# A change to a kernel

A Trainium2 kernel in raw Bass. Each change is traced through the code before it is run; then its result is given, and at the end why.

## The inputs

From the reference program:

~~~python
kernel_name = 'mk_adj_preln_d1_adj_256_e1df86'
_drawn_inputs = setup_inputs
def setup_inputs(seed: int = 0):
    np.random.seed(seed)
    _w = jnp.asarray
    def _rec_inputs():
        import jax
        import jax.numpy as jnp
        _gk = jax.random.key(seed)
        x = -0.0005207 + 1.001 * jax.random.normal(jax.random.fold_in(_gk, 1), (4096, 256), jnp.float32)
        _a = jax.random.bernoulli(jax.random.fold_in(_gk, 2), 0.00195312, (4096, 4096))
        _a = jnp.logical_or(_a, jnp.eye(4096, dtype=bool))
        _af = _a.astype(jnp.float32)
        _af = _af * jax.random.uniform(jax.random.fold_in(_gk, 3), (4096, 4096), jnp.float32, 0.05, 1)
        adj = _af
        return x, adj
    x, adj = _rec_inputs()
    def _L0_gnn_setup():
        import jax, jax.numpy as jnp
        import numpy as np
        D_IN = 256
        D_ATTN = 64
        STEPS = 2
        TOP_P = 0.9
        TAU = 1.0
        LN_EPS = 1e-05
        N_NODES = 8192
        def _top_p_attention(X, W1, W2, W3):
            q = X @ W1.T @ W2.T
            k = X @ W3.T
            logits = q @ k.T / TAU
            probs = jax.nn.softmax(logits, axis=-1)
            idx = jnp.argsort(-probs, axis=-1)
            sp = jnp.take_along_axis(probs, idx, axis=-1)
            cs = jnp.cumsum(sp, axis=-1)
            keep_sorted = cs - sp < TOP_P
            rows = jnp.arange(probs.shape[0])[:, None]
            mask = jnp.zeros(probs.shape, dtype=bool).at[rows, idx].set(keep_sorted)
            A = probs * mask
            return A / jnp.maximum(A.sum(-1, keepdims=True), 1e-12)
        key = jax.random.key(seed)
        ks = jax.random.split(key, 8)
        N, d, da, steps = (N_NODES, D_IN, D_ATTN, STEPS)
        X = jax.random.normal(ks[0], (N, d), dtype=jnp.float32)
        S = jax.random.uniform(ks[1], (N, N), dtype=jnp.float32)
        W1 = jax.random.normal(ks[2], (da, d), dtype=jnp.float32) / np.sqrt(d)
        W2 = jax.random.normal(ks[3], (da, da), dtype=jnp.float32) / np.sqrt(da)
        W3 = jax.random.normal(ks[4], (da, d), dtype=jnp.float32) / np.sqrt(d)
        U1 = jax.random.normal(ks[5], (steps, d, d), dtype=jnp.float32) / np.sqrt(d)
        U2 = jax.random.normal(ks[6], (steps, d, d), dtype=jnp.float32) / np.sqrt(d)
        ln_g = jnp.ones((d,), dtype=jnp.float32)
        ln_b = jnp.zeros((d,), dtype=jnp.float32)
        return {'X': X, 'S': S, 'W1': W1, 'W2': W2, 'W3': W3, 'U1': U1, 'U2': U2, 'ln_g': ln_g, 'ln_b': ln_b}
    _L0_gnn_all = _L0_gnn_setup()
    _L0_gnn_in = {k: v for k, v in _L0_gnn_all.items() if k in ('W1', 'W2', 'W3', 'U1', 'U2', 'ln_g', 'ln_b', )}
    del _L0_gnn_all
    return {
        "x": x,
        "adj": adj,
        "L0_gnn_W1": _L0_gnn_in["W1"],
        "L0_gnn_W2": _L0_gnn_in["W2"],
        "L0_gnn_W3": _L0_gnn_in["W3"],
        "L0_gnn_U1": _L0_gnn_in["U1"],
        "L0_gnn_U2": _L0_gnn_in["U2"],
        "L0_gnn_ln_g": _L0_gnn_in["ln_g"],
        "L0_gnn_ln_b": _L0_gnn_in["ln_b"],
    }
def setup_inputs(seed=0):
    import zlib
    import numpy as np
    out = dict(_drawn_inputs(seed))
    spreads = {'L0_gnn_ln_g': (1.0, 0.2), 'L0_gnn_ln_b': (0.0, 0.1)}
    factors = {}
    for name, (base, spread) in spreads.items():
        noise = np.random.default_rng([zlib.crc32(name.encode()), seed]).standard_normal(out[name].shape)
        drawn = base * np.exp(spread * noise) if base else spread * noise
        out[name] = jnp.asarray(drawn.astype(out[name].dtype))
    for name, factor in factors.items():
        out[name] = (out[name] * factor).astype(out[name].dtype)
    return out
~~~

## The kernel

This version passes the check below. Parts that the changes do not touch are left out, as marked.

~~~python
from contextlib import ExitStack
import math
import concourse.bass as bass
from concourse import mybir
from concourse.alu_op_type import AluOpType as ALU
ACT = mybir.ActivationFunctionType
AX = mybir.AxisListType.X
F32 = mybir.dt.float32
F32R = mybir.dt.float32r
I32 = mybir.dt.int32
U8 = mybir.dt.uint8
P = 128
# ... lines 13 to 19 left out
QP = 0.135
# ... lines 21 to 33 left out
def adj_preln_kernel(nc, x_d, adj_d, w1_d, w2t_d, w3t_d, u1t_d, u2t_d, g_d, b_d, out_d):
    NT, _, D = x_d.shape
    N = NT * P
    STEPS = 2
    A = w1_d.shape[0]
    KT = D // P
    LC = 1024
    NLC = N // LC
    NPC = 8
    PJ = NT // NPC
    RING = 6
    PARTS = 4
    PT = NT // PARTS
    GR = 4
    NG = NT // GR
    W = D + 1
    HALF = N // 2
    CH = NT // 2
    ZR = 8
    assert D == 256 and A == 64 and NT == 32 and NLC == 4
    with ExitStack() as ctx:
        def sb(name, shape, dt=F32):
            return ctx.enter_context(nc.sbuf_tensor(name, shape, dt))
        def sem(name):
            return ctx.enter_context(nc.semaphore(name))
        def scratch(name, shape, dt=F32):
            return nc.dram_tensor(name, shape, dt, kind="Internal").ap()
        q_s = scratch("q_s", (STEPS, NT, P, 2, P))
# ... lines 62 to 70 stand in the diff
        AT = sb("AT", [P, N])
        adj = sb("adj", [P, RING, PJ * P])
        sink = sb("sink", [P, N], U8)
        qt = sb("qt", [P, 2, 2, P], F32R)
        ident = sb("ident", [P, P])
        wkq = sb("wkq", [P, 2, KT, P])
        gb = wkq[:, :, :, :].rearrange("p a k n -> p a (k n)")
        zf = sb("zf", [P, ZR, D])
# ... lines 79 to 86 stand in the diff
        y_t = sb("y_t", [P, D])
        kq_t = sb("kq_t", [P, 3, P], F32R)
        cand = sb("cand", [P, CANDS])
        order = sb("order", [P, 1 + DEPTH])
        before = sb("before", [P, 1 + DEPTH])
        spare = sb("spare", [P, DEPTH])
        flag_a = sb("flag_a", [P, 32])
# ... lines 94 to 119 left out
        rs = sb("rs", [P, NT])
        mv = sb("mv", [P, NT, 2])
        rstd = sb("rstd", [P, NT])
        nmr = sb("nmr", [P, NT])
# ... lines 124 to 128 left out
        try_bits = sb("try_bits", [P, 1], I32)
        one_bit = sb("one_bit", [P, 1], I32)
        anyi = sb("anyi", [P, 1], I32)
        psL = ctx.enter_context(nc.psum_tensor("psL", [P, 2, LC], F32))
        psP = ctx.enter_context(nc.psum_tensor("psP", [P, 2, 512], F32))
        psR = ctx.enter_context(nc.psum_tensor("psR", [P, 512], F32))
        psA = ctx.enter_context(nc.psum_tensor("psA", [P, 512], F32))
# ... lines 136 to 142 stand in the diff
        u_in = sem("u_in")
        k_in = sem("k_in")
        v_in = sem("v_in")
# ... lines 146 to 151 stand in the diff
        at_in = [[sem(f"at_in{h}{i}") for i in range(2)] for h in range(2)]
        ident_zero = sem("ident_zero")
        ident_ready = sem("ident_ready")
        norm_ready = sem("norm_ready")
        h_ready = sem("h_ready")
        fold_psum = sem("fold_psum")
        fold_ready = sem("fold_ready")
        first_xt_psum = sem("first_xt_psum")
        first_xt = sem("first_xt")
        first_kq_psum = sem("first_kq_psum")
# ... lines 162 to 168 left out
        sums_ready = [sem(f"sums_ready{i}") for i in range(3)]
        fracs_ready = [sem(f"fracs_ready{i}") for i in range(3)]
        powers_ready = [sem(f"powers_ready{i}") for i in range(3)]
        step_ready = [sem(f"step_ready{i}") for i in range(2)]
        thr_ready = sem("thr_ready")
        flag_ready = sem("flag_ready")
        turned = sem("turned")
# ... lines 176 to 183 stand in the diff
        xt_ready = sem("xt_ready")
        post_psum = sem("post_psum")
        v_ready = sem("v_ready")
        y0_ready = sem("y0_ready")
        hi_ready = sem("hi_ready")
        z_ready = sem("z_ready")
        kq_ready = sem("kq_ready")
        h_done = sem("h_done")
        stats_ready = sem("stats_ready")
        root_ready = sem("root_ready")
        y_ready = sem("y_ready")
        q_stored = sem("q_stored")
        kq_stored = sem("kq_stored")
        v_stored = sem("v_stored")
        z_stored = sem("z_stored")
        out_stored = sem("out_stored")
# ... lines 200 to 205 stand in the diff
            return slice(g * GR * P, (g + 1) * GR * P)
        FIRST_BODY, LAST_BODY = -3, NT + 1
        def tile(t):
# ... lines 209 to 234 stand in the diff
        row_of = {}
        count = 0
        for n in range(STEPS):
            for b in range(FIRST_BODY, LAST_BODY + 1):
                first_piece[n, b] = count
                at_row_end = count + sum(places(n, b)[:2])
                if sum(places(n, b)[:2]) and at_row_end % NPC == 0:
                    row_of[n, b] = at_row_end // NPC - 1
                count += sum(places(n, b))
        PIECES = count
        assert PIECES == 2 * NT * NPC and len(row_of) == 2 * NT
# ... lines 246 to 254 stand in the diff
        def _(sp):
            sp.dma_start(wkq[:, 0, :, 0:A], w3t_d.rearrange("(k p) a -> p k a", p=P)).then_inc(weights_in, 16)
            sp.dma_start(wkq[:, 0, :, A:P], w3t_d.rearrange("(k p) a -> p k a", p=P)).then_inc(weights_in, 16)
            sp.dma_start(x_t[0:A, 0:D], w1_d[:, :]).then_inc(weights_in, 16)
# ... lines 259 to 265 stand in the diff
                    sp.dma_start(u[:, :, s * D:(s + 1) * D], u_d[s].rearrange("(k p) n -> p k n", p=P)).then_inc(u_in, 16)
            issued = 0
            def pieces(limit):
                nonlocal issued
                while issued < min(limit, PIECES):
                    g, i = divmod(issued, NPC)
                    if issued >= RING:
                        sp.wait_ge(adj_used, issued - RING + 1)
                    sp.dma_start(adj[:, issued % RING, :],
                                 adj_d[g % NT, :, i * PJ * P:(i + 1) * PJ * P]).then_inc(adj_in[issued % RING], 16)
                    issued += 1
# ... lines 277 to 283 stand in the diff
            def load_q(n, t):
                G = n * NT + t
                if t >= 2:
                    sp.wait_ge(logits_ready, NLC * (G - 1))
                sp.dma_start(qt[:, t % 2, :, :].bitcast(F32), q_s[n, t]).then_inc(q_in[t % 2], 16)
            def load_k(t0, t1):
                sp.dma_start(K2[:, t0 * P:t1 * P].bitcast(F32).rearrange("p (t n) -> p t n", t=t1 - t0),
                             k_s[t0:t1].rearrange("t p n -> p t n")).then_inc(k_in, 16)
            def store_turned(G, h):
# ... lines 293 to 295 left out
                for b in range(4):
                    sp.dma_start(t_s[G % 2, h, :, :, :, b, :].rearrange("c a j x -> c (a j) x"),
                                 M[32 * b:32 * b + 32, h * HALF:(h + 1) * HALF].rearrange("c (j x) -> c j x", x=64)
                                 ).then_inc(m_stored[h], 16)
            def load_turned(G, h):
# ... lines 301 to 303 left out
                for a in range(4):
                    sp.dma_start(AT[32 * a:32 * a + 32, h * HALF:(h + 1) * HALF],
                                 t_s[G % 2, h, :, a].rearrange("c j b x -> c (j b x)")).then_inc(at_in[h][G % 2], 16)
            def body(n, b):
# ... lines 308 to 317 left out
                    load_turned(G - 1, 1)
                pieces(first_piece[n, b] + RING)
                if n == 1 and b == -3:
                    sp.wait_ge(kq_stored, 32 * NT)
                    load_q(1, 0)
                    load_k(NT - 2, NT)
                    load_q(1, 1)
# ... lines 325 to 330 stand in the diff
                    sp.dma_start(z_s[t], z_t[:]).then_inc(z_stored, 16)
                    sp.wait_ge(kq_ready, t + 1)
                    sp.dma_start(k_s[t], kq_t[:, 0, :].bitcast(F32)).then_inc(kq_stored, 16)
# ... lines 334 to 352 stand in the diff
                    sp.dma_start(x_t[:], x_d[0]).then_inc(xt_in, 16)
                if n == 1 and b >= -2 and tile(b + 6):
                    t = b + 6
                    sp.wait_ge(z_stored, 16 * (t + 1))
                    if t >= ZR:
                        sp.wait_ge(h_done, t - ZR + 1)
                    sp.dma_start(zf[:, t % ZR, :], z_s[t]).then_inc(z_in[t % ZR], 16)
# ... lines 360 to 369 left out
            sp.wait_ge(kq_stored, 32 * NT)
        @block.gpsimd
        def _(pool):
            V = nc.gpsimd
            V.memset(ident[:], 0.0).then_inc(ident_zero, 1)
            pool.wait_ge(ident_zero, 1)
            V.affine_select(out=ident[:], in_=ident[:], compare_op=ALU.not_equal, fill=1.0, base=0,
# ... lines 377 to 382 left out
            def fractions(n, t, role):
# ... lines 384 to 387 left out
                V.tensor_scalar(w_count, ssum[p], 0.5, N / 2 - margin, ALU.mult, ALU.add)
                settle()
                V.tensor_scalar(frac[p][:, 0:3:2], frac[p][:, 0:3:2], 0.5, 1.0, ALU.add, ALU.mult)
# ... lines 391 to 394 left out
                V.tensor_scalar(frac[p][:, 1:2], frac[p][:, 3:4], -1.0, 1.0, ALU.mult, ALU.add).then_inc(fracs_ready[role], 1)
            def update(n, t, role):
# ... lines 397 to 404 left out
                V.tensor_scalar(w_step, w_z1, -quantile_of(TOP_P) * math.sqrt(0.5 * RELAX), spread[p], ALU.add, ALU.mult)
# ... lines 406 to 408 left out
                V.tensor_scalar(w_mass, w_step, 1.0, thr[p], ALU.add, ALU.mult)
                settle()
                if role != LAST:
                    V.tensor_scalar(thr[p], w_step, 1.0, w_mass, ALU.add, ALU.mult).then_inc(step_ready[role], 1)
                else:
                    V.tensor_scalar(thr[p], w_step, 1.0, w_mass, ALU.add, ALU.mult)
                    settle()
                    V.tensor_scalar(thr[p], thr[p], w_few, None, ALU.add).then_inc(thr_ready, 1)
            def normalise(t):
# ... lines 418 to 422 left out
                x, y, w = nmr[:, 0:1], rstd[:, 0:1], tmpn[:, 0:1]
                for i in range(NEWTON):
# ... lines 425 to 428 left out
                    V.tensor_scalar(w, w, -0.5, 1.5, ALU.mult, ALU.add)
# ... lines 430 to 432 left out
                V.tensor_scalar(y_t[:], z_t[:], mv[:, 0, 0:1], rstd[:, 0:1], ALU.subtract, ALU.mult).then_inc(root_ready, 1)
                settle()
                pool.wait_ge(xt_in, 16 * (t + 1))
                V.tensor_tensor(x_t[:], x_t[:], gb[:, 1, :], ALU.add)
                V.tensor_tensor(y_t[:], y_t[:], gb[:, 0, :], ALU.mult)
                settle()
                V.tensor_tensor(y_t[:], y_t[:], x_t[:], ALU.add).then_inc(y_ready, 1)
# ... lines 440 to 455 left out
        def _(pe):
            pe.wait_ge(ident_ready, 1)
            pe.wait_ge(weights_in, 80)
            for k in range(KT):
                last = nc.tensor.matmul(psA[:, k * P:(k + 1) * P], x_t[0:A, k * P:(k + 1) * P], y_t[0:A, 0:P],
                                        start=True, stop=True)
            last.then_inc(fold_psum, 1)
            pe.wait_ge(fold_ready, 1)
            def first_transposes(g):
                pe.wait_ge(h_ready, GR * (g + 1))
                if g >= 2:
                    pe.wait_ge(first_xt, g - 1)
                for k in range(KT):
                    for j in range(GR):
                        last = nc.tensor.transpose(first_xt_ps[g % 2][:, (k * GR + j) * P:(k * GR + j + 1) * P],
                                                   XA[:, g * GR + j, k * P:(k + 1) * P], ident[:])
                last.then_inc(first_xt_psum, 1)
            first_transposes(0)
            for g in range(NG):
                if g + 1 < NG:
                    first_transposes(g + 1)
                pe.wait_ge(first_xt, g + 1)
                if g >= 2:
# ... lines 479 to 486 stand in the diff
                j = NLC * (n * NT + t) + c
                if j >= 2:
                    pe.wait_ge(logits_taken, j - 1)
                for h in range(LC // 512):
                    lo = c * LC + h * 512
                    o = psL[:, c % 2, h * 512:(h + 1) * 512]
                    nc.tensor.matmul(o, qt[:, t % 2, 0, :], K2[:, lo:lo + 512], start=True, stop=False)
                    last = nc.tensor.matmul(o, qt[:, t % 2, 1, :], K2[:, lo:lo + 512], start=False, stop=True)
                last.then_inc(logits_ready, 1)
# ... lines 496 to 515 stand in the diff
                G = n * NT + t
                pe.wait_ge(at_in[h][G % 2], 64 * (G // 2 + 1))
                if h == 0:
                    if n == 0 and t > 0:
                        pe.wait_ge(mixed_ready, t)
                    elif n == 1 and t == 0:
                        pe.wait_ge(v_in, 16)
                    elif n == 1:
                        pe.wait_ge(h_done, t)
                for j in range(CH):
                    jt = h * CH + j
                    last = nc.tensor.matmul(psA[:, 0:D], lhs[:, h, j // 2, j % 2], XA[:, jt, 0:D],
# ... lines 528 to 567 stand in the diff
                if tile(b + 2):
                    logits(n, b + 2, 2)
                    logits(n, b + 2, 3)
                adjacency(j, a[0])
# ... lines 572 to 577 stand in the diff
                    if n == 0 and b == -3:
                        pe.wait_ge(first_lo, NG)
                    if n == 1 and b == -3:
                        pe.wait_ge(k_in, 32)
                    pe.wait_ge(q_in[(b + 3) % 2], 16 * (n * NT // 2 + (b + 3) // 2 + 1))
                    logits(n, b + 3, 0)
                    logits(n, b + 3, 1)
# ... lines 585 to 587 left out
                if n == 0 and has_event(b):
                    turn_posts(b)
            for n in range(STEPS):
                for b in range(FIRST_BODY, LAST_BODY + 1):
                    body(n, b)
        @block.scalar
        def _(act):
# ... lines 595 to 601 stand in the diff
            for g in range(NG):
                act.wait_ge(first_kq_psum, g + 1)
                nc.scalar.copy(K2[:, group(g)], first_k_ps[g % 2])
                nc.scalar.copy(M[:, group(g)].bitcast(F32R), first_q_ps[g % 2]).then_inc(first_hi, 1)
                for i in range((g + 3) * GR, min((g + 4) * GR, NT)):
                    normed(i)
            def relu_sum(n, t, role):
# ... lines 609 to 615 left out
                nc.scalar.activation(sink[:], E[G % 3][:], ACT.Relu, bias=thr[p], scale=-1.0, accum_out=rsum[p])
            def sign_sum(n, t, role):
# ... lines 618 to 620 left out
                nc.scalar.activation(sink[:], E[G % 3][:], ACT.Sign, bias=thr[p], scale=-1.0,
                                     accum_out=ssum[p]).then_inc(sums_ready[role], 1)
            def powers(n, t, role):
# ... lines 624 to 626 left out
                nc.scalar.activation(power[p], frac[p].bitcast(I32), ACT.Exp, bias=pbias,
                                     scale=QP * math.log(2) / 2 ** 23).then_inc(powers_ready[role], 1)
            def body(n, b):
# ... lines 630 to 634 left out
                if tile(b):
                    sign_sum(n, b, LAST)
                if n == 0 and tile(b - 2):
                    act.wait_ge(attn_read, 2 * (G - 1))
                    act.wait_ge(al_ready, G - 1)
                    nc.scalar.activation(xa_t[:], psA[:, 0:D], ACT.Copy, scale=al[(G - 2) % 4]).then_inc(mixed_ready, 1)
# ... lines 641 to 652 stand in the diff
                    sign_sum(n, b + 1, MID)
                if tile(b + 2):
                    q = (G + 2) % 4
                    act.wait_ge(rowmax_ready, G + 3)
                    nc.scalar.activation(E[(G + 2) % 3][:], E[(G + 2) % 3][:], ACT.Exp, bias=negmax[q], scale=-1.0,
                                         accum_out=total[q]).then_inc(exp_ready, 1)
                if tile(b + 1):
                    powers(n, b + 1, MID)
                if tile(b + 2):
# ... lines 662 to 682 stand in the diff
        @block.vector
        def _(v):
            V = nc.vector
            def fence():
                v.drain()
            def rsqrt_guess(y, x):
                V.tensor_scalar(y.bitcast(I32), x.bitcast(I32), -0.5, float(0x5F3759DF), ALU.mult, ALU.add)
            def rsqrt(y, x, w):
                rsqrt_guess(y, x)
                for _ in range(NEWTON):
# ... lines 693 to 695 left out
                    V.scalar_tensor_tensor(w, w, -0.5, x, ALU.mult, ALU.mult)
                    fence()
                    V.scalar_tensor_tensor(y, w, 1.5, y, ALU.add, ALU.mult)
                fence()
            V.memset(one, 1.0)
            V.memset(pbias, -127.0 * QP * math.log(2) - math.log(QS) + 0.5 * math.log(0.5 * RELAX))
# ... lines 702 to 714 stand in the diff
                fence()
                V.tensor_scalar(nmr[:, ts], mv[:, ts, 1], LN_EPS, None, ALU.add)
                fence()
                rsqrt(rstd[:, ts], nmr[:, ts], tmpn[:, ts])
# ... lines 719 to 732 stand in the diff
            V.tensor_copy(wkq[:, 1, :, :].rearrange("p k n -> p (k n)"), psA[:, 0:KT * P]).then_inc(fold_ready, 1)
            first_norm(1)
            take_xt(0)
            for g in range(NG):
                if g % 2 == 0 and g // 2 + 2 < PARTS:
                    first_norm(g // 2 + 2)
                if g + 1 < NG:
                    take_xt(g + 1)
                low_parts(g)
            def guess(n, t):
# ... lines 743 to 745 left out
                V.tensor_scalar(tt, total[p], b, None, ALU.add)
                V.reciprocal(rtotal[p], total[p])
                fence()
                V.reciprocal(hh, tt)
# ... lines 750 to 752 left out
            def advance(p):
                V.tensor_scalar(hh, dd, 0.5, 1.0, ALU.mult, ALU.add)
# ... lines 755 to 759 left out
            def list_below(G, half):
                e, p = E[G % 3], G % 4
                c = slice(half * HALF, (half + 1) * HALF)
                V.scalar_tensor_tensor(M[:, c], e[:, c], thr[p], e[:, c], ALU.is_le, ALU.mult,
                                       accum_out=below2 if half else below)
            def segments(s0, s1):
                for s in range(s0, s1):
                    w = N // SEGS
                    V.max(cand[:, 8 * s:8 * s + 8], M[:, s * w:(s + 1) * w])
# ... lines 769 to 778 left out
            def smallest_kept(p):
                V.tensor_tensor_scan(before[:], order[:], order[:], 0.0, ALU.add, ALU.max)
# ... lines 781 to 786 left out
                V.scalar_tensor_tensor(bad, before[:, DEPTH - 1:DEPTH], target[p], bad, ALU.is_lt, ALU.add)
# ... lines 788 to 791 left out
                V.scalar_tensor_tensor(bad, estar, top8, bad, ALU.is_le, ALU.add)
# ... lines 793 to 821 left out
            def keep(G, least, half):
                e = E[G % 3]
# ... lines 824 to 826 left out
            def refine(G):
                p = G % 4
                fence()
                V.scalar_tensor_tensor(gm, thr[p], MARGIN, order[:, 0:1], ALU.mult, ALU.add)
                fence()
                V.tensor_scalar(gm, gm, rtotal[p], -TOP_P, ALU.mult, ALU.add)
# ... lines 833 to 842 left out
            def by_bits(G):
                e, p = E[G % 3], G % 4
                V.memset(lo_bits[:], 0)
                V.memset(one_bit[:], 1 << 29)
                with v.Fori(0, 30) as _:
# ... lines 848 to 851 left out
                    V.scalar_tensor_tensor(M[:], e[:], try_bits[:].bitcast(F32), e[:], ALU.is_ge, ALU.mult,
# ... lines 853 to 860 left out
            def drop_ties(G):
                e, p = E[G % 3], G % 4
                V.tensor_scalar(M[:], e[:], res, None, ALU.is_equal)
                V.tensor_scalar(ylim, res, 1e-37, None, ALU.max)
                V.tensor_tensor(gab, kept[0][p], kept[1][p], ALU.add)
                fence()
                V.tensor_tensor_scan(M[:], M[:], M[:], 0.0, ALU.add, ALU.max)
                V.reciprocal(ylim, ylim)
                V.tensor_tensor(gab, target[p], gab, ALU.subtract)
                fence()
                V.scalar_tensor_tensor(gab, M[:, N - 1:N], res, gab, ALU.mult, ALU.add)
# ... lines 872 to 874 left out
                V.tensor_scalar(ylim, ylim, 1.0, None, ALU.add)
                fence()
                V.scalar_tensor_tensor(M[:], M[:], ylim, e[:], ALU.is_ge, ALU.mult)
                fence()
                V.scalar_tensor_tensor(e[:], M[:], res, e[:], ALU.not_equal, ALU.mult, accum_out=kept[0][p])
                V.memset(kept[1][p], 0.0)
            def drop_few(G):
                e, p = E[G % 3], G % 4
# ... lines 883 to 887 left out
            def drop_last(G):
                V.tensor_scalar(spare[:], cand[:, 0:DEPTH], estar, None, ALU.is_ge, ALU.add, accum_out=gab)
# ... lines 890 to 894 left out
                V.scalar_tensor_tensor(openr, order[:, DEPTH:1 + DEPTH], estar, take, ALU.is_ge, ALU.add)
# ... lines 896 to 919 left out
                with v.Else():
                    v.nop()
                v.nop()
            turned_to = M[:, :].rearrange("p (h a i r j) -> p h i j a r", h=2, a=4, i=CH // 2, j=2)
            def turn(G, h):
                V.transpose(turned_to[:, h], E[G % 3][:, h * HALF:(h + 1) * HALF].rearrange(
# ... lines 926 to 934 stand in the diff
                out = n == 1 and tile(b - 2)
                if tile(b - 1) or out:
                    fence()
                if tile(b - 1):
                    turn(G - 1, 0)
                if out:
# ... lines 941 to 943 left out
                    V.scalar_tensor_tensor(z_t[:], psA[:, 0:D], al[(G - 2) % 4], zf[:, (b - 2) % ZR, :], ALU.mult,
                                           ALU.add).then_inc(h_done, 1)
# ... lines 946 to 948 left out
                if out:
                    V.bn_stats(stats[:], z_t[:])
                if tile(b + 2):
                    take_logits(n, b + 2, 1)
                if tile(b - 1):
                    turn(G - 1, 1)
                    V.scalar_tensor_tensor(al0, kept[0][(G - 1) % 4], kept[1][(G - 1) % 4], rtotal[(G - 1) % 4],
                                           ALU.add, ALU.mult)
# ... lines 957 to 966 left out
                if out:
                    V.tensor_scalar(nmr[:, 0:1], mv[:, 0, 1:2], LN_EPS, None, ALU.add)
                if tile(b - 1):
                    V.reciprocal(al0, al0)
# ... lines 971 to 973 left out
                if out:
                    V.tensor_scalar(rstd[:, 0:1].bitcast(I32), nmr[:, 0:1].bitcast(I32), -0.5, float(0x5F3759DF),
                                    ALU.mult, ALU.add).then_inc(stats_ready, 1)
                if tile(b - 1):
                    V.tensor_tensor(al[(G - 1) % 4], al0, rtotal[(G - 1) % 4], ALU.mult).then_inc(al_ready, 1)
                if tile(b):
                    if G > 0:
                        v.wait_ge(m_stored[0], 64 * G)
                    else:
                        v.wait_ge(q_stored, 32 * NG)
                    v.wait_ge(thr_ready, G + 1)
                    list_below(G, 0)
                    fence()
                    segments(0, SEGS // 2)
# ... lines 988 to 996 stand in the diff
                    list_below(G, 1)
                    fence()
                    above(G)
                    segments(SEGS // 2, SEGS)
                if r is not None and r >= NT:
                    f = zf[:, (r - NT) % ZR, :]
                    v.wait_ge(adj_used, NPC * (r + 1))
                    v.wait_ge(z_in[(r - NT) % ZR], 16 * ((r - NT) // ZR + 1))
                    V.scalar_tensor_tensor(f, psR[:, 0:D], rs[:, r - NT:r - NT + 1], f, ALU.mult, ALU.add).then_inc(f_done, 1)
                if tile(b):
                    fence()
                    rounds()
# ... lines 1009 to 1015 stand in the diff
                    v.wait_ge(hi_ready, b - 1)
                    V.tensor_tensor(kq_t[A:P, 0, :], ps_kq[A:P, 0:P], kq_t[A:P, 0, :].bitcast(F32), ALU.subtract)
                    V.tensor_tensor(kq_t[:, 2, :], ps_kq[:, P:2 * P], kq_t[:, 1, :].bitcast(F32),
                                    ALU.subtract).then_inc(kq_ready, 1)
                if tile(b):
                    V.scalar_tensor_tensor(ekeep, bad, 0.0, estar, ALU.is_equal, ALU.mult)
                    V.scalar_tensor_tensor(flag_a[:, 0:1], bad, OPEN, tie, ALU.mult, ALU.add)
# ... lines 1023 to 1069 left out
~~~

## The check

Each version is built for the chip and then run in the instruction-level simulator with its race detector on. The run must end, and the outputs must be finite and agree with the reference within bounds. A version can fail by a data race, a semaphore race, a deadlock, NaN or inf, wrong values, a read of memory that it has not written, or a refusal by the build. The simulator fills memory that was never written with NaN and refuses most reads of bytes that still belong to an earlier tile.

## Change 1, to the kernel above

~~~diff
--- before.py
+++ after.py
@@ -62,9 +62,11 @@
         k_s = scratch("k_s", (NT, P, P))
         v_s = scratch("v_s", (NT, P, D))
         z_s = scratch("z_s", (NT, P, D))
+        x1_s = scratch("x1_s", (NT, P, D))
+        y0_s = scratch("y0_s", (NT, P, D))
         t_s = scratch("t_s", (2, 2, P // 4, 4, CH // 2, 4, 64))
-        XA = sb("XA", [P, NT, W])
-        XB = sb("XB", [P, NT, D])
+        XA = sb("XA", [P, NT, D])
+        XB = sb("XB", [P, NT, W])
         K2 = sb("K2", [P, N], F32R)
         E = [sb(f"E{i}", [P, N]) for i in range(3)]
         M = sb("M", [P, N])
@@ -79,8 +81,8 @@
         u1 = zf[:, 0:4, :].rearrange("p (k a) n -> p k (a n)", k=KT)
         u2 = zf[:, 4:8, :].rearrange("p (k a) n -> p k (a n)", k=KT)
         xa_t = sb("xa_t", [P, D])
-        y1_t = sb("y1_t", [P, D])
-        xT = sb("xT", [P, 6, P])
+        y0_t = sb("y0_t", [P, D])
+        xT = sb("xT", [P, KT, P])
         v_t = sb("v_t", [P, D])
         z_t = sb("z_t", [P, D])
         x_t = sb("x_t", [P, D])
@@ -136,7 +138,6 @@
         psP_all = psP[:, :, :].rearrange("p a n -> p (a n)")
         ps_z = psP[:, 0, 0:D]
         ps_v = psP[:, 0, D:2 * D]
-        ps_y0 = psP[:, 1, 0:D]
         ps_kq = psP[:, 1, D:2 * D]
         x_in = [sem(f"x_in{i}") for i in range(PARTS)]
         weights_in = sem("weights_in")
@@ -146,6 +147,8 @@
         gb_in = sem("gb_in")
         q_in = [sem(f"q_in{i}") for i in range(2)]
         z_in = [sem(f"z_in{i}") for i in range(ZR)]
+        x1_in = [sem(f"x1_in{i}") for i in range(4)]
+        y0_in = [sem(f"y0_in{i}") for i in range(4)]
         xt_in = sem("xt_in")
         adj_in = [sem(f"adj_in{i}") for i in range(RING)]
         m_stored = [sem(f"m_stored{h}") for h in range(2)]
@@ -176,8 +179,10 @@
         al_ready = sem("al_ready")
         attn_read = sem("attn_read")
         adj_used = sem("adj_used")
-        scales_ready = sem("scales_ready")
-        adj_taken = sem("adj_taken")
+        x1_psum = sem("x1_psum")
+        x1_taken = sem("x1_taken")
+        x1_stored = [sem(f"x1_stored{i}") for i in range(4)]
+        y0_stored = sem("y0_stored")
         f_done = sem("f_done")
         mixed_ready = sem("mixed_ready")
         xt_psum = sem("xt_psum")
@@ -200,6 +205,13 @@
         ctx.enter_context(nc.allow_non_contiguous_dma(reason="rows of 512 bytes and more"))
         block = ctx.enter_context(nc.Block())
         first_xt_ps = [psL[:, 0, :], psP_all]
+        first_xt_at = [AT[:, g * KT * GR * P:(g + 1) * KT * GR * P] for g in range(4)] + [
+            E[2][:, g * KT * GR * P:(g + 1) * KT * GR * P] for g in range(4)]
+        X1_ORDER = list(range(NT // 2, NT)) + list(range(NT // 2))
+        X1_TILES = {-2: 12, -1: 14, 0: 6}
+        X1_EARLY = {-2: 2, -1: 2, 0: 4}
+        x1_ps = [psP[:, 0, :], psP[:, 1, :], psR[:, :], psA[:, :]]
+        x1_stage = [xa_t, y0_t, v_t, z_t]
         first_k_ps = [psL[:, 1, 0:512], psR[:, :]]
         first_q_ps = [psL[:, 1, 512:1024], psA[:, :]]
         def group(g):
@@ -209,26 +221,22 @@
             return 0 <= t < NT
         def places(n, b):
             if n == 0:
-                if b < -2 or b == NT + 1:
+                if b < 0 or b == NT + 1:
                     return (0, 0, 0, 0)
-                if b == -2:
+                if b == 0:
                     return (0, 0, 2, 2)
-                if b < NT - 2:
+                if b < NT:
                     return (2, 2, 2, 2)
-                if b == NT - 2:
-                    return (2, 2, 0, 0)
-                if b == NT - 1:
-                    return (0, 0, 2, 2)
                 return (2, 2, 0, 0)
-            if b == -3:
-                return (4, 0, 0, 0)
-            if b < 0:
+            if b == -2:
+                return (0, 8, 2, 2)
+            if b == -1:
                 return (0, 4, 2, 2)
             if b == 0:
                 return (0, 4, 2, 0)
-            if b < NT - 4:
+            if 0 < b < NT - 3:
                 return (3, 3, 2, 0)
-            if b == NT - 4:
+            if b == NT - 3:
                 return (3, 3, 0, 0)
             return (0, 0, 0, 0)
         first_piece = {}
@@ -246,9 +254,16 @@
         def row(n, b):
             return row_of.get((n, b))
         def event(b):
-            return b + 1
+            return b - 1
         def has_event(b):
-            return -1 <= b <= NT
+            return tile(b - 1)
+        x1_first = {}
+        for b in sorted(X1_TILES):
+            x1_first[b] = sum(X1_TILES[c] for c in X1_TILES if c < b)
+        def x1_tiles(n, b):
+            if n > 0 or b not in X1_TILES:
+                return range(0)
+            return range(x1_first[b], x1_first[b] + X1_TILES[b])
         def tiles_before(b):
             return min(max(b - 1, 0), NT)
         @block.sync
@@ -259,7 +274,7 @@
             sp.dma_start(y_t[0:A, 0:A], w2t_d[:, :]).then_inc(weights_in, 16)
             sp.dma_start(y_t[0:A, A:P], w2t_d[:, :]).then_inc(weights_in, 16)
             for i in range(PARTS):
-                sp.dma_start(XB[:, i * PT:(i + 1) * PT, :],
+                sp.dma_start(XB[:, i * PT:(i + 1) * PT, 0:D],
                              x_d[i * PT:(i + 1) * PT].rearrange("t p d -> p t d")).then_inc(x_in[i], 16)
             for u, u_d in ((u1, u1t_d), (u2, u2t_d)):
                 for s in range(STEPS):
@@ -277,7 +292,7 @@
             pieces(RING)
             for g in range(NG):
                 sp.wait_ge(first_lo, g + 1)
-                for part, hold in ((0, M), (1, E[2])):
+                for part, hold in ((0, M), (1, E[1])):
                     sp.dma_start(q_s[0, g * GR:(g + 1) * GR, :, part, :].rearrange("t p n -> p t n"),
                                  hold[:, group(g)].rearrange("p (t n) -> p t n", t=GR)).then_inc(q_stored, 16)
             sp.wait_ge(q_stored, 32 * NG)
@@ -325,6 +340,22 @@
                 pieces(first_piece[n, b] + RING + sum(places(n, b)[:2]))
                 if b >= -2 and tile(b + 4):
                     load_q(n, b + 4)
+                for i in x1_tiles(n, b):
+                    sp.wait_ge(x1_taken, i + 1)
+                    sp.dma_start(x1_s[X1_ORDER[i]], x1_stage[i % 4][:]).then_inc(x1_stored[i % 4], 16)
+                if n == 0 and b == 0:
+                    for i in range(4):
+                        sp.wait_ge(x1_stored[i], 4 * NT)
+                    for r in range(3):
+                        sp.dma_start(zf[:, r, :], x1_s[r]).then_inc(x1_in[r], 16)
+                if n == 0 and b > 0 and tile(b + 2):
+                    r = b + 2
+                    if r >= 4:
+                        sp.wait_ge(y0_ready, r - 3)
+                    sp.dma_start(zf[:, r % 4, :], x1_s[r]).then_inc(x1_in[r % 4], 16)
+                if n == 0 and row(n, b) is not None:
+                    sp.wait_ge(y0_ready, row(n, b) + 1)
+                    sp.dma_start(y0_s[row(n, b)], y0_t[:]).then_inc(y0_stored, 16)
                 if n == 0 and tile(b - 2):
                     t = b - 2
                     sp.wait_ge(z_ready, t + 1)
@@ -334,19 +365,22 @@
                     sp.dma_start(q_s[1, t], kq_t[:, 1:3, :].bitcast(F32)).then_inc(kq_stored, 16)
                     sp.wait_ge(v_ready, t + 1)
                     sp.dma_start(v_s[t], v_t[:]).then_inc(v_stored, 16)
-                if n == 0 and b == NT - 1:
-                    sp.wait_ge(post_psum, event(NT - 2) + 1)
-                    sp.wait_ge(z_stored, 16 * 4)
-                    for t in range(4):
-                        sp.dma_start(zf[:, t, :], z_s[t]).then_inc(z_in[t % ZR], 16)
                 if n == 0 and b == NT:
                     sp.wait_ge(logits_ready, NLC * NT)
                     sp.wait_ge(kq_stored, 32 * (NT - 2))
                     load_k(0, NT - 2)
+                    sp.wait_ge(z_stored, 16 * 4)
+                    for t in range(4):
+                        sp.dma_start(zf[:, t, :], z_s[t]).then_inc(z_in[t % ZR], 16)
+                    sp.wait_ge(adj_used, NPC * NT)
+                    sp.wait_ge(y0_stored, 16 * NT)
+                    for i in range(4):
+                        sp.dma_start(XB[:, i * PT:(i + 1) * PT, 0:D],
+                                     y0_s[i * PT:(i + 1) * PT].rearrange("t p d -> p t d")).then_inc(y0_in[i], 16)
                 if n == 1 and b == -3:
                     sp.wait_ge(v_stored, 16 * NT)
                     sp.wait_ge(attn_read, 2 * NT)
-                    sp.dma_start(XA[:, :, 0:D], v_s.rearrange("t p d -> p t d")).then_inc(v_in, 16)
+                    sp.dma_start(XA[:, :, :], v_s.rearrange("t p d -> p t d")).then_inc(v_in, 16)
                     sp.wait_ge(post_psum, event(NT) + 1)
                     sp.dma_start(gb[:, 0, :], g_d[:, :]).then_inc(gb_in, 16)
                     sp.dma_start(gb[:, 1, :], b_d[:, :]).then_inc(gb_in, 16)
@@ -479,8 +513,7 @@
                     pe.wait_ge(first_lo, g - 1)
                 for w, o in ((0, first_k_ps[g % 2]), (1, first_q_ps[g % 2])):
                     for k in range(KT):
-                        a0 = (g % 2 * KT + k) * GR * P
-                        last = nc.tensor.matmul(o, wkq[:, w, k, :], AT[:, a0:a0 + GR * P],
+                        last = nc.tensor.matmul(o, wkq[:, w, k, :], first_xt_at[g][:, k * GR * P:(k + 1) * GR * P],
                                                 start=(k == 0), stop=(k == KT - 1))
                 last.then_inc(first_kq_psum, 1)
             def logits(n, t, c):
@@ -496,20 +529,22 @@
             def adjacency(first, number):
                 for j in range(first, first + number):
                     g, i = divmod(j, NPC)
-                    X_adj, w = (XA, W) if g < NT else (XB, D)
+                    w = W if g < NT else D
+                    if g == NT and i % 2 == 0:
+                        pe.wait_ge(y0_in[i // 2], 16)
                     if i == 0:
-                        if g == NT:
-                            pe.wait_ge(y0_ready, NT)
-                        if 0 < g <= NT:
-                            pe.wait_ge(adj_taken, g)
-                        elif g > NT:
+                        if g == 0:
+                            pe.wait_ge(x1_taken, NT)
+                        elif g <= NT:
+                            pe.wait_ge(y0_ready, g)
+                        else:
                             pe.wait_ge(f_done, g - NT)
-                        nc.tensor.matmul(psR[:, 0:w], ident[:], X_adj[:, g % NT, :], start=True, stop=False)
+                        nc.tensor.matmul(psR[:, 0:w], ident[:], XB[:, g % NT, 0:w], start=True, stop=False)
                     pe.wait_ge(adj_in[j % RING], 16 * (j // RING + 1))
                     for k in range(PJ):
                         jt = i * PJ + k
                         last = nc.tensor.matmul(psR[:, 0:w], adj[:, j % RING, k * P:(k + 1) * P],
-                                                X_adj[:, jt, :], start=False, stop=(jt == NT - 1))
+                                                XB[:, jt, 0:w], start=False, stop=(jt == NT - 1))
                     last.then_inc(adj_used, 1)
             lhs = AT[:, :].rearrange("p (h i m j) -> p h i j m", h=2, i=CH // 2, j=2)
             def attention(n, t, h):
@@ -528,40 +563,34 @@
                                             start=(jt == 0), stop=(jt == NT - 1))
                 last.then_inc(attn_read, 1)
             def turn_posts(b):
-                if b > -1:
+                if b > 1:
                     pe.wait_ge(v_ready, tiles_before(b))
-                    pe.wait_ge(y0_ready, min(b + 1, NT))
                     pe.wait_ge(kq_ready, tiles_before(b))
                     pe.wait_ge(z_ready, tiles_before(b))
-                src = []
-                if tile(b - 1):
-                    pe.wait_ge(mixed_ready, b)
-                    src += [(0, xa_t[:, 0:P]), (1, xa_t[:, P:D])]
-                r = row(0, b)
-                if r is not None and r < NT:
-                    pe.wait_ge(adj_taken, r + 1)
-                    src += [(2, y1_t[:, 0:P]), (3, y1_t[:, P:D]), (4, XA[:, r, 0:P]), (5, XA[:, r, P:D])]
-                for i, s in src:
-                    last = nc.tensor.transpose(psP_all[:, i * P:(i + 1) * P], s, ident[:])
+                pe.wait_ge(mixed_ready, b)
+                for i in range(KT):
+                    last = nc.tensor.transpose(psP_all[:, i * P:(i + 1) * P], xa_t[:, i * P:(i + 1) * P], ident[:])
                 last.then_inc(xt_psum, 1)
             def project(b):
                 pe.wait_ge(xt_ready, event(b) + 1)
-                if b == -1:
+                for k in range(KT):
+                    last = nc.tensor.matmul(psP[:, 0, :], xT[:, k, :], u2[:, k, :], start=(k == 0), stop=(k == KT - 1))
+                for w in range(2):
+                    for k in range(KT):
+                        last = nc.tensor.matmul(ps_kq[:, w * P:(w + 1) * P], wkq[:, w, k, :], xT[:, k, :],
+                                                start=(k == 0), stop=(k == KT - 1))
+                last.then_inc(post_psum, 1)
+            def product(i):
+                t = X1_ORDER[i]
+                if i == 0:
                     pe.wait_ge(u_in, 64)
-                if tile(b - 1):
-                    for k in range(KT):
-                        last = nc.tensor.matmul(psP[:, 0, :], xT[:, k, :], u2[:, k, :], start=(k == 0), stop=(k == KT - 1))
-                    for w in range(2):
-                        for k in range(KT):
-                            last = nc.tensor.matmul(ps_kq[:, w * P:(w + 1) * P], wkq[:, w, k, :], xT[:, k, :],
-                                                    start=(k == 0), stop=(k == KT - 1))
-                r = row(0, b)
-                if r is not None and r < NT:
-                    for s in range(2):
-                        for k in range(KT):
-                            last = nc.tensor.matmul(ps_y0, xT[:, (4 if s == 0 else 2) + k, :], u1[:, k, s * D:(s + 1) * D],
-                                                    start=(s + k == 0), stop=(s + k == KT))
-                last.then_inc(post_psum, 1)
+                if i >= 4:
+                    pe.wait_ge(x1_taken, i - 3)
+                for k in range(KT):
+                    a0 = (k * GR + t % GR) * P
+                    last = nc.tensor.matmul(x1_ps[i % 4], first_xt_at[t // GR][:, a0:a0 + P], u1[:, k, :],
+                                            start=(k == 0), stop=(k == KT - 1))
+                last.then_inc(x1_psum, 1)
             def body(n, b):
                 j = first_piece[n, b]
                 a = places(n, b)
@@ -572,6 +601,8 @@
                 adjacency(j + a[0], a[1])
                 if n == 0 and has_event(b - 1):
                     project(b - 1)
+                for i in x1_tiles(n, b):
+                    product(i)
                 if tile(b - 1):
                     attention(n, b - 1, 0)
                 if tile(b + 3):
@@ -595,7 +626,7 @@
             def normed(i):
                 if i % PT == 0:
                     act.wait_ge(norm_ready, i // PT + 1)
-                nc.scalar.activation(XA[:, i, 0:D], XB[:, i, :], ACT.Relu, bias=nmr[:, i:i + 1],
+                nc.scalar.activation(XA[:, i, :], XB[:, i, 0:D], ACT.Relu, bias=nmr[:, i:i + 1],
                                      scale=rstd[:, i:i + 1]).then_inc(h_ready, 1)
             for i in range(3 * GR):
                 normed(i)
@@ -641,12 +672,8 @@
                 if tile(b + 1):
                     relu_sum(n, b + 1, MID)
                 if n == 0 and has_event(b - 1):
-                    r = row(0, b - 1)
                     act.wait_ge(xt_psum, event(b - 1) + 1)
-                    lo = 0 if tile(b - 2) else 2
-                    hi = 6 if r is not None and r < NT else 2
-                    nc.scalar.copy(xT[:, lo:hi, :].rearrange("p k n -> p (k n)"),
-                                   psP_all[:, lo * P:hi * P]).then_inc(xt_ready, 1)
+                    nc.scalar.copy(xT[:, :, :].rearrange("p k n -> p (k n)"), psP_all[:, 0:D]).then_inc(xt_ready, 1)
                 if tile(b):
                     powers(n, b, LAST)
                 if tile(b + 1):
@@ -662,21 +689,15 @@
                     relu_sum(n, b + 2, FIRST)
                     sign_sum(n, b + 2, FIRST)
                 if n == 0 and has_event(b - 1):
-                    r = row(0, b - 1)
                     act.wait_ge(post_psum, event(b - 1) + 1)
-                    if tile(b - 2):
-                        if b - 2 > 0:
-                            act.wait_ge(kq_stored, 32 * (b - 2))
-                        nc.scalar.copy(kq_t[:, 0:2, :].rearrange("p a n -> p (a n)"), ps_kq).then_inc(hi_ready, 1)
-                        if b - 2 > 0:
-                            act.wait_ge(v_stored, 16 * (b - 2))
-                        nc.scalar.copy(v_t[:], ps_v).then_inc(v_ready, 1)
-                    if r is not None and r < NT:
-                        nc.scalar.copy(XB[:, r, :], ps_y0).then_inc(y0_ready, 1)
-                r = row(n, b)
-                if r is not None and r < NT:
-                    act.wait_ge(scales_ready, r + 1)
-                    nc.scalar.activation(y1_t[:], psR[:, 0:D], ACT.Copy, scale=rs[:, r:r + 1]).then_inc(adj_taken, 1)
+                    if b - 2 > 0:
+                        act.wait_ge(kq_stored, 32 * (b - 2))
+                    nc.scalar.copy(kq_t[:, 0:2, :].rearrange("p a n -> p (a n)"), ps_kq).then_inc(hi_ready, 1)
+                    if b - 2 > 0:
+                        act.wait_ge(v_stored, 16 * (b - 2))
+                    else:
+                        act.wait_ge(x1_stored[2], 4 * NT)
+                    nc.scalar.copy(v_t[:], ps_v).then_inc(v_ready, 1)
             for n in range(STEPS):
                 for b in range(FIRST_BODY, LAST_BODY + 1):
                     body(n, b)
@@ -702,13 +723,13 @@
             V.memset(flag_a[:], 0.0)
             for i in range(8):
                 V.memset(ramp[:, i:i + 1], float(i))
-            V.memset(XA[:, :, D:W], 1.0)
-            row_stats = AT[:, 2 * KT * GR * P:2 * KT * GR * P + 6 * NT].rearrange("p (t s) -> p t s", s=6)
+            V.memset(XB[:, :, D:W], 1.0)
+            row_stats = E[0][:, 0:6 * NT].rearrange("p (t s) -> p t s", s=6)
             def first_norm(i):
                 ts = slice(i * PT, (i + 1) * PT)
                 v.wait_ge(x_in[i], 16)
                 for j in range(i * PT, (i + 1) * PT):
-                    V.bn_stats(row_stats[:, j, :], XB[:, j, :])
+                    V.bn_stats(row_stats[:, j, :], XB[:, j, 0:D])
                 fence()
                 for j in range(i * PT, (i + 1) * PT):
                     V.bn_aggr(mv[:, j, :], row_stats[:, j, :])
@@ -719,14 +740,11 @@
                 V.scalar_tensor_tensor(nmr[:, ts], mv[:, ts, 0], -1.0, rstd[:, ts], ALU.mult, ALU.mult).then_inc(norm_ready, 1)
             def take_xt(g):
                 v.wait_ge(first_xt_psum, g + 1)
-                if g >= 2:
-                    v.wait_ge(first_kq_psum, g - 1)
-                a0 = g % 2 * KT * GR * P
-                V.tensor_copy(AT[:, a0:a0 + KT * GR * P], first_xt_ps[g % 2]).then_inc(first_xt, 1)
+                V.tensor_copy(first_xt_at[g], first_xt_ps[g % 2]).then_inc(first_xt, 1)
             def low_parts(g):
                 v.wait_ge(first_hi, g + 1)
                 V.tensor_tensor(K2[A:P, group(g)], first_k_ps[g % 2][A:P, :], K2[A:P, group(g)].bitcast(F32), ALU.subtract)
-                V.tensor_tensor(E[2][:, group(g)].bitcast(F32R), first_q_ps[g % 2], M[:, group(g)],
+                V.tensor_tensor(E[1][:, group(g)].bitcast(F32R), first_q_ps[g % 2], M[:, group(g)],
                                 ALU.subtract).then_inc(first_lo, 1)
             first_norm(0)
             v.wait_ge(fold_psum, 1)
@@ -926,9 +944,20 @@
                     "p (i j a r) -> p i j a r", i=CH // 2, j=2, a=4)).then_inc(turned, 1)
             def take_logits(n, t, c):
                 G = n * NT + t
+                if G == 1 and c == 0:
+                    v.wait_ge(q_stored, 32 * NG)
+                if G == 2 and c == 0:
+                    v.wait_ge(x1_psum, NT // 2)
                 v.wait_ge(logits_ready, NLC * G + c + 1)
                 V.tensor_scalar(E[G % 3][:, c * LC:(c + 1) * LC], psL[:, c % 2, :], -1.0, None, ALU.mult, ALU.min,
                                 accum_out=cmin[G % 4][:, c:c + 1]).then_inc(logits_taken, 1)
+            def take_product(i):
+                t = X1_ORDER[i]
+                v.wait_ge(x1_psum, i + 1)
+                V.tensor_copy(XB[:, t, 0:D], x1_ps[i % 4][:, D:2 * D])
+                if i >= 4:
+                    v.wait_ge(x1_stored[i % 4], 16 * (i // 4))
+                V.tensor_copy(x1_stage[i % 4][:], x1_ps[i % 4][:, 0:D]).then_inc(x1_taken, 1)
             def body(n, b):
                 G = n * NT + b
                 p = G % 4
@@ -988,9 +1017,22 @@
                 r = row(n, b)
                 if r is not None and r < NT:
                     v.wait_ge(adj_used, NPC * (r + 1))
-                    V.reciprocal(rs[:, r:r + 1], psR[:, D:W]).then_inc(scales_ready, 1)
+                    V.reciprocal(rs[:, r:r + 1], psR[:, D:W])
+                early = X1_EARLY[b] if x1_tiles(n, b) else 0
+                for i in x1_tiles(n, b)[:early]:
+                    take_product(i)
                 if tile(b + 2):
                     guess(n, b + 2)
+                for i in x1_tiles(n, b)[early:]:
+                    take_product(i)
+                if r is not None and r < NT:
+                    if not tile(b + 2):
+                        fence()
+                    v.wait_ge(x1_in[r % 4], 16 * (r // 4 + 1))
+                    if r > 0:
+                        v.wait_ge(y0_stored, 16 * r)
+                    V.scalar_tensor_tensor(y0_t[:], psR[:, 0:D], rs[:, r:r + 1], zf[:, r % 4, :], ALU.mult,
+                                           ALU.add).then_inc(y0_ready, 1)
                 if tile(b):
                     if G > 0:
                         v.wait_ge(m_stored[1], 64 * G)
@@ -1009,7 +1051,6 @@
                     smallest_kept(p)
                 if n == 0 and tile(b - 2):
                     v.wait_ge(v_ready, b - 1)
-                    v.wait_ge(y0_ready, min(b + 1, NT))
                     if b - 2 > 0:
                         v.wait_ge(z_stored, 16 * (b - 2))
                     V.tensor_tensor(z_t[:], ps_z, XA[:, b - 2, 0:D], ALU.add).then_inc(z_ready, 1)
~~~

### Trace

1. Hunks in order.
 - Scratch: `x1_s` and `y0_s` are added. `XA` becomes [P,NT,D] and `XB` [P,NT,W].
 - SBUF: `y1_t` becomes `y0_t`; `xT` shrinks from 6 to KT blocks.
 - `ps_y0` goes. Semaphores `x1_in`, `y0_in`, `x1_psum`, `x1_taken`, `x1_stored`, `y0_stored` come; `scales_ready` and `adj_taken` go.
 - `first_xt_at` spreads the transposed h over all of AT and E[2]. `x1_ps` uses psP 0/1, psR, psA; `x1_stage` uses xa_t, y0_t, v_t, z_t.
 - `places`, `event` and `has_event` are rescheduled.
 - SP: low q parts come from E[1]; x1 is stored and reloaded into zf; y0 is stored and reloaded into XB; the z loads move.
 - PE: `product` is new; `adjacency` uses XB only; `turn_posts` and `project` lose their y0 parts.
 - ACT: the y0 and y1 copies go. DVE: `take_product` and the y0 formula come; `row_stats` moves to E[0].

2. Space and algebra. XA loses 128 bytes per partition, XB gains 128, and xT loses 2048, so SBUF shrinks. The old y0 was h·U1[0] plus (scaled adjacency·h)·U1[1]. `product` multiplies h by all 512 columns of `u1[:, k, :]`. Columns D:2D go to XB as the adjacency operand, and columns 0:D go to x1_s. Then `psR*rs + zf` gives the same sum by linearity. The block index `(k * GR + t % GR) * P` matches the transpose layout. Each output is 512 fp32, one bank. The result is equal up to rounding.

3. Piece counts. For n=0, b=0 gives 4, b=1..31 give 8 each, and b=32 gives 4: 256. Row r ends at b=r+1: at b=1, 4+4=8 is row 0; at b=32, 252+4=256 is row 31. For n=1, b=-3 falls through to zero; then 12+8+6+28·8+6=256. At b=-2, 256+8=264 ends row 32; at b=1, 282+6=288 ends row 35; at b=29, 506+6=512 ends row 63. There are 64 rows and 512 pieces, so the asserts hold.

4. First phase storage. Does each new home have stale readers? AT takes groups 0..3 and E[2] groups 4..7, 1024 floats each, with no reuse; that makes the removed `first_kq_psum` wait in `take_xt` unnecessary. PSUM reuse is still held by `first_xt` in `first_transposes`. Low q parts in E[1] are read by the DMA to q_s; the new `v.wait_ge(q_stored, 32 * NG)` at G==1 holds the overwrite. E[0] `row_stats` is used only by DVE before its logits, with fences in between.

5. E[2] at G=2. The first 16 entries of X1_ORDER are tiles 16..31, exactly groups 4..7. DVE waits `x1_psum` 16 in body 0; PE has issued 12+14=26 products by the end of body -1. The wait is sufficient and reachable.

6. Product pipeline. Product 0 follows `first_lo` NG, so psR, psA and psP are free of their first-phase readers. Product i≥4 waits `x1_taken` i-3, so product 4 needs product 0 taken. DVE takes 2 early in body -2, then `guess`, then 10; the counts are 12, 14, 6. `guess` depends on logits that PE issues before the products, so no cycle is seen. DVE strict FIFO, as the Trainium skill's PSUM page states, covers the XB copy before the counted stage copy. `x1_stored[i % 4]` at 16·(i//4) holds one store in flight per semaphore. The eighth store on each reaches 128 = 4·NT.

7. SP during products. At b=-2, `load_q(0,2)` waits logits_ready 4, which PE issues at the start of body -2, before the products. At b=-1, tile 3's load needs 8; at b=0, tile 4's needs 12; the same pattern holds. These loads precede the stores, so PE's q needs are met. `pieces` stays at limit 6 until b=1. No hang here.

8. Does anything overwrite AT before tiles 0..15 are multiplied? `load_turned` has waits in left-out lines. Tile 0 is turned by DVE only in body 1, after all 32 takes. SP itself has waited `x1_taken` 32 and all `x1_stored` in body 0 before issuing `load_turned(G - 1, 1)` of tile 0. The first half's loading position is partly hidden, but its data needs `turn(0, 0)`. Nothing printed leaves the AT write unordered.

9. Staging tiles reused later. v_t has `act.wait_ge(x1_stored[2], 4 * NT)`. xa_t has no such wait in ACT: can the first mix overwrite a stage being stored? The mix waits `attn_read` 2, both halves of tile 0. The second half needs the at_in load that SP issues after waiting all four x1_stored counts. That orders xa_t. z_t's first write waits `v_ready`, downstream of the same mix. y0_t's first write waits `x1_in[0]`, issued after those same SP waits.

10. zf. u1 lies in slots 0..3 and u2 in 4..7. x1 rows load only slots r%4, after all products. Row 3 loads at b=1; row 4 at b=2 waits y0_ready 1; row 31 at b=29 waits 28. Row r is read in body r+1, two bodies after issue at the earliest or later, with `x1_in` at 16·(r//4+1). At b=32 SP waits y0_ready 32 for the last store before loading z rows 0..3, replacing the removed post_psum wait. u2 slots reload only after `post_psum` 32.

11. y0 formula on DVE. rs is written by `reciprocal` and read as a scalar operand; the Trainium skill's VectorE page warns such a read can be stale. `guess` holds a printed `fence()`, and bodies 30..32 take the explicit one. A middle trip, b=10: row 9 waits adj_used 80, x1_in[1] 48, y0_stored 144. PE provides the last pieces in a[0]+a[1] of body 10, SP stored row 8 in body 9. Row 10's first matmul waits y0_ready 10, after psR is read. SP needs adj_used 72 in its last body 9 `pieces` call, met by PE's body 9; so the loop advances.

12. XB. x is read by DVE stats and ACT `normed`; the latter precedes transposes and products, hence the overwrite. The ones column is DVE's memset, ordered before `x1_taken` 32, which PE waits at g==0. At b=32 XB reloads after adj_used 256 and y0_stored 512. In step 2 piece i uses four tiles, and `y0_in[i // 2]` covers eight, including tile 0 for the ident matmul. XA for v waits attn_read 64; the last z addition is covered by SP's z_ready wait in body 33.

13. PSUM after the products. psA is first written by attention after at_in, psR after x1_taken 32, psP by `turn_posts(1)` after both in PE order. Events are b=1..32, event(b)=b-1. At b=2 ACT waits xt_psum 1, PE then xt_ready 1, ACT post_psum 1; at b=33 all are 32. `turn_posts(b)` still waits v, kq and z for b-1 tiles, so dropping y0_ready loses no reader of psP.

14. Weighing. No fault follows from the printed lines. The riskiest access is the first ACT write of xa_t, closed through `sp.wait_ge(x1_stored[i], 4 * NT)`, the following AT load and `attn_read`. Some risk remains in the unprinted `load_turned` and body lines. The forecast is a pass.

Verdict before the run: it passes the check (chance of passing: 80 in 100).

### Result

The version passed the check. It also gave the right result on a Trainium2 chip.

## Why change 1 passed

A near version failed with a semaphore race:

~~~text
SemaphoreRace: DVE (I-17886) waits for semaphore $175 x1_stored >= 16, which can be met by SP (I-101) (incremented it to 16) and also by SP (I-107) (incremented it to 64): on hardware the wait may pass after either.
~~~

From that version to this one:

~~~diff
--- before.py
+++ after.py
@@ -182,5 +182,5 @@
         x1_psum = sem("x1_psum")
         x1_taken = sem("x1_taken")
-        x1_stored = sem("x1_stored")
+        x1_stored = [sem(f"x1_stored{i}") for i in range(4)]
         y0_stored = sem("y0_stored")
         f_done = sem("f_done")
@@ -343,7 +343,8 @@
                 for i in x1_tiles(n, b):
                     sp.wait_ge(x1_taken, i + 1)
-                    sp.dma_start(x1_s[X1_ORDER[i]], x1_stage[i % 4][:]).then_inc(x1_stored, 16)
+                    sp.dma_start(x1_s[X1_ORDER[i]], x1_stage[i % 4][:]).then_inc(x1_stored[i % 4], 16)
                 if n == 0 and b == 0:
-                    sp.wait_ge(x1_stored, 16 * NT)
+                    for i in range(4):
+                        sp.wait_ge(x1_stored[i], 4 * NT)
                     for r in range(3):
                         sp.dma_start(zf[:, r, :], x1_s[r]).then_inc(x1_in[r], 16)
@@ -696,5 +697,5 @@
                         act.wait_ge(v_stored, 16 * (b - 2))
                     else:
-                        act.wait_ge(x1_stored, 16 * NT)
+                        act.wait_ge(x1_stored[2], 4 * NT)
                     nc.scalar.copy(v_t[:], ps_v).then_inc(v_ready, 1)
             for n in range(STEPS):
@@ -956,5 +957,5 @@
                 V.tensor_copy(XB[:, t, 0:D], x1_ps[i % 4][:, D:2 * D])
                 if i >= 4:
-                    v.wait_ge(x1_stored, 16 * (i - 3))
+                    v.wait_ge(x1_stored[i % 4], 16 * (i // 4))
                 V.tensor_copy(x1_stage[i % 4][:], x1_ps[i % 4][:, 0:D]).then_inc(x1_taken, 1)
             def body(n, b):
~~~

The place most easily broken is the reuse of the four staging tiles in `take_product`. Product i overwrites `x1_stage[i % 4]`, so the store of product i-4 must have read it.

The passing code gives each staging tile its own semaphore and waits `v.wait_ge(x1_stored[i % 4], 16 * (i // 4))`. The next store on that semaphore is issued only after `sp.wait_ge(x1_taken, i + 1)`, which follows this wait. So one store at most is in flight per semaphore, and only store i-4 can complete the count.

The near version used one `x1_stored` with `16 * (i - 3)`. For i=4 that is 16, while stores 0 to 3 may all be in flight. The message shows it: the DVE wait for 16 can be met by SP (I-101), which took it to 16, or by SP (I-107), which took it to 64, the fourth store. The pair is likely stores 0 and 3.

The Trainium skill's DMA page states the rule: when two DMAs in flight share one semaphore, a wait for the earlier one alone is not safe, because partial increments of the later one can fill the count; it asks for one semaphore per in-flight slot. The full-count waits, `4 * NT` = 128 on each of four semaphores, cover eight stores apiece.

The trace in hindsight. Step 6 decided it: one store in flight per `x1_stored` semaphore, with the eighth store reaching 128.

Step 7 holds in "`pieces` stays at limit 6 until b=1". The printed second call is `pieces(first_piece[n, b] + RING + sum(places(n, b)[:2]))`. At b=0 that gives 6, and the first printed call in b=1 has `first_piece` 4, limit 10.

Step 10's "two bodies after issue at the earliest or later" is false: rows 0 to 2, loaded in body 0, are read in bodies 1 to 3, so row 0 is read one body after its load; from row 3 on, row r is loaded in body r-2 and read in body r+1, three bodies later.

Steps 8 and 9 rested on left-out lines of `load_turned` and `body`. The result settles these for the simulator and the one chip run.

To carry over. When a change stores through several rotating staging tiles by DMA, check that every store which increments the semaphore of a tile's reuse wait, and which that wait does not count, is ordered after the wait or after the stores that the wait counts; a semaphore on which only one store can be in flight is one way to get this.
